# A change to a kernel

A Trainium2 kernel in Tile. Each change is traced through the code before it is run; then its result is given, and at the end why.

## The inputs

The reference program's inputs, by name, type and shape:

~~~text
x: float32 [2, 128, 64, 64]
L0_conv_ln1_w: float32 [128]
L0_conv_w_qkv: float32 [640, 128]
L0_conv_w_dw: float32 [640, 1, 3, 3]
L0_conv_temperature: float32 [4, 1, 1]
L0_conv_w_po: float32 [128, 128]
L0_conv_ln2_w: float32 [128]
L0_conv_w_proj: float32 [128, 128]
L0_conv_b_proj: float32 [128]
L1_conv_w2: float32 [128, 128, 1, 3]
L1_conv_p6w: float32 [1, 128, 7, 1]
L1_conv_w7: float32 [128, 1, 1, 5]
L1_conv_w8: float32 [128, 1, 5, 5]
L1_conv_p9w: float32 [1, 1, 7, 128]
L2_conv_kr_w: float32 [32, 32, 64, 33]
L2_conv_kr_x: float32 [32, 32, 64, 33]
L2_conv_kr_y: float32 [32, 32, 64, 33]
L2_conv_kr_z: float32 [32, 32, 64, 33]
L2_conv_ki_w: float32 [32, 32, 64, 33]
L2_conv_ki_x: float32 [32, 32, 64, 33]
L2_conv_ki_y: float32 [32, 32, 64, 33]
L2_conv_ki_z: float32 [32, 32, 64, 33]
L3_conv_wq: float32 [128, 128]
L3_conv_bq: float32 [128]
L3_conv_wk: float32 [128, 128]
L3_conv_bk: float32 [128]
L3_conv_wv: float32 [128, 128]
L3_conv_bv: float32 [128]
~~~

## The kernel

This version passes the check below. Parts that the changes do not touch are left out, as marked.

~~~python
import math
from contextlib import ExitStack
import numpy as np
import concourse.bass as bass
import concourse.tile as tile
from concourse import mybir
from concourse._compat import with_exitstack
F32 = mybir.dt.float32
AF = mybir.ActivationFunctionType
ALU = mybir.AluOpType
AX = mybir.AxisListType
PSUM = bass.MemoryType.PSUM
B, C, H, W = 2, 128, 64, 64
S = H * W
CH = 512
NCH = S // CH
ROWS = CH // W
NQT = S // 128
# ... lines 19 to 29 left out
    first = dict(k)
# ... lines 31 to 67 left out
    where, at, parts = {}, 0, []
    for name, a in blocks.items():
        full = np.zeros((128, a.shape[1]), np.float32)
# ... lines 71 to 86 left out
    for n, _ in enumerate(main):
        if n % every == every - 1:
            next(side, None)
    for _ in side:
        pass
def _group_stats(nc, pool, psum_tile, x, cst, eps_t):
    st = pool.tile([128, NCH, 6], F32, tag="gn_st", name="gn_st")
    for c in range(NCH):
        nc.vector.bn_stats(st[:, c, :], x[:, c * CH : (c + 1) * CH])
    mv = pool.tile([128, 2], F32, tag="gn_mv", name="gn_mv")
    nc.vector.bn_aggr(mv, st)
    pm = psum_tile()
    nc.tensor.matmul(pm[:, 0:1], cst["group"], mv[:, 0:1], start=True, stop=True)
    mean = pool.tile([128, 1], F32, tag="gn_mean", name="gn_mean")
    nc.vector.tensor_copy(mean, pm[:, 0:1])
    d = pool.tile([128, 1], F32, tag="gn_d", name="gn_d")
    nc.vector.tensor_sub(d, mv[:, 0:1], mean)
    e = pool.tile([128, 1], F32, tag="gn_e", name="gn_e")
    nc.vector.scalar_tensor_tensor(e, d, d, mv[:, 1:2], ALU.mult, ALU.add)
    pv = psum_tile()
    nc.tensor.matmul(pv[:, 0:1], cst["group"], e, start=True, stop=True)
    sd = pool.tile([128, 1], F32, tag="gn_sd", name="gn_sd")
    nc.scalar.activation(sd, pv[:, 0:1], AF.Sqrt, bias=eps_t)
    rstd = pool.tile([128, 1], F32, tag="gn_rstd", name="gn_rstd")
    nc.vector.reciprocal(rstd, sd)
    return mean, rstd
def _normalized(nc, out, x, mean, rstd):
    nc.vector.tensor_scalar(out, x, mean, rstd, ALU.subtract, ALU.mult)
# ... lines 115 to 123 left out
    pm = pool.tile([128, nh, NQT, NCH], F32, tag="max_part", name="max_part")
# ... lines 125 to 129 left out
                ps = ps_pool.tile([128, 2, CH], F32, tag="sp", name="ps_max")
# ... lines 131 to 143 left out
        pt = ps_pool.tile([128, 2, CH], F32, tag="sp", name="ps_maxt")
# ... lines 145 to 150 left out
def _attn_pass(nc, p_pool, ps_pool, acc_pool, blocks, q, k, values, hs, d, nh, done):
    waiting = []
    acc = [None]
    def multiply(qb, kt, p, w):
        if kt == 0 and p == 0:
            acc[0] = acc_pool.tile([128, CH], F32, tag="acc", name="ps_acc")
        for jj in range(2):
            r = hs * (p + jj)
            nc.tensor.matmul(
                acc[0][r : r + hs, :],
                values(kt, p + jj),
                w[:, jj, :],
                start=(kt == 0),
                stop=(kt == NQT - 1),
            )
        if kt == NQT - 1 and p + 2 == nh:
            done(qb, acc[0])
    for qb in range(NCH):
        qm = blocks[qb % len(blocks)]
        _own_rows(nc, qm, q, slice(qb * CH, (qb + 1) * CH), hs, d + 1, nh)
        for kt in range(NQT):
            for p in range(0, nh, 2):
                ps = ps_pool.tile([128, 2, CH], F32, tag="sp", name="ps_s")
# ... lines 174 to 183 left out
                waiting.append((qb, kt, p, w))
                if len(waiting) > 1:
                    multiply(*waiting.pop(0))
# ... lines 187 to 191 left out
def _layer0_general(ctx, tc, X, a, cst, eps5):
    nc = tc.nc
    HS, D, NH = 64, 32, 2
    one = ctx.enter_context(tc.tile_pool(name="l0_one", bufs=1))
    small = ctx.enter_context(tc.tile_pool(name="l0_small", bufs=2))
    spp = ctx.enter_context(tc.tile_pool(name="l0_sp", bufs=3, space=PSUM))
    accp = ctx.enter_context(tc.tile_pool(name="l0_acc", bufs=2, space=PSUM))
    def sp():
        return spp.tile([128, 2, CH], F32, tag="sp", name="ps_sp")
    def acc():
        return accp.tile([128, CH], F32, tag="acc", name="ps_acc")
    ident = cst["ident"]
    w_po = one.tile([128, 128], F32, name="w_po")
# ... lines 205 to 207 left out
    ln1 = _col(nc, one, a["L0_conv_ln1_w"], "ln1")
    ln2 = _col(nc, one, a["L0_conv_ln2_w"], "ln2")
    b_pr = _col(nc, one, a["L0_conv_b_proj"], "b_pr")
    temp = one.tile([128, 1], F32, name="temp")
# ... lines 212 to 215 left out
    wc = one.tile([128, 9, 5 * C], F32, name="wc")
    with tc.tile_pool(name="l0_w", bufs=2) as wp:
        w_qkv = wp.tile([128, 5 * C], F32, name="w_qkv", bufs=1)
        nc.sync.dma_start(w_qkv, a["L0_conv_w_qkv"])
        for t in range(9):
            w_dw = wp.tile([128, 5 * C], F32, name="w_dw")
# ... lines 222 to 225 left out
    vt = one.tile([128, NQT, 2, 3, 32], F32, name="vt")
# ... lines 227 to 233 left out
    def inverse_std(pool, y):
        pc = acc()
        nc.tensor.matmul(pc, cst["center"], y, start=True, stop=True)
        sq = pool.tile([128, CH], F32, tag="ch", name="sq")
        nc.scalar.activation(sq, pc, AF.Square)
        pv = acc()
        nc.tensor.matmul(pv, cst["mean"], sq, start=True, stop=True)
        sd = pool.tile([128, CH], F32, tag="ch", name="sd")
        nc.scalar.activation(sd, pv, AF.Sqrt, bias=eps5)
        r = pool.tile([128, CH], F32, tag="ch", name="r")
        nc.vector.reciprocal(r, sd)
        return r
    def convolved(xn, grp, c):
        ps = acc()
        out = ps.rearrange("p (h w) -> p h w", w=W)
        for t in range(9):
            nc.tensor.matmul(
                out,
                wc[:, t, grp * C : (grp + 1) * C],
                xn[:, c * ROWS + t // 3 : (c + 1) * ROWS + t // 3, t % 3 : t % 3 + W],
                start=(t == 0),
                stop=(t == 8),
            )
        return ps
    def top(t):
        return _max_pass(nc, small, spp, ident, max_blocks, qs[t], ks[t], HS, D, NH)
    def inverse_norm(pool, ss, name):
        n = pool.tile([128, 1], F32, tag=name, name=name)
        nc.vector.tensor_reduce(n, ss, AX.X, ALU.add)
        nc.scalar.activation(n, n, AF.Sqrt)
        nc.vector.tensor_scalar_max(n, n, 1e-12)
        nc.vector.reciprocal(n, n)
        return n
    for b in range(B):
        x = X[:, b, :]
        with tc.tile_pool(name="l0_xn", bufs=1) as xp, tc.tile_pool(name="l0_ch", bufs=5) as cp:
            mean, rstd = _group_stats(nc, small, acc, x, cst, eps5)
            xn = xp.tile([128, H + 2, W + 2], F32, name="xn")
# ... lines 272 to 276 left out
                g = cp.tile([128, CH], F32, tag="ch", name="g")
# ... lines 278 to 287 left out
            ss = small.tile([128, 4, NCH], F32, tag="ss", name="ss")
# ... lines 289 to 291 left out
                    junk = cp.tile([128, CH], F32, tag="ch", name="junk")
# ... lines 293 to 302 left out
            sc = small.tile([128, 1], F32, tag="sc", name="sc")
# ... lines 304 to 311 left out
            def channels_and_values():
                gram = sp()
                for c in range(NCH):
                    raw = cp.tile([128, 2, CH], F32, tag="ch2", name="raw", bufs=2)
                    for n, grp in ((0, 3), (1, 4)):
                        ps = convolved(xn, grp, c)
                        junk = cp.tile([128, CH], F32, tag="ch", name="junk")
# ... lines 319 to 321 left out
                    tok = cp.tile([128, 2, CH], F32, tag="ch2", name="tok", bufs=2)
# ... lines 323 to 343 left out
                g2 = small.tile([128, 128], F32, tag="g2", name="g2", bufs=1)
                nc.vector.tensor_scalar_mul(g2, gram[:, 0, :128], nk2)
                pt = sp()
# ... lines 347 to 358 left out
                a2 = small.tile([128, 128], F32, tag="a2", name="a2", bufs=1)
# ... lines 360 to 364 left out
                for c in range(NCH):
                    ps = convolved(xn, 2, c)
                    v = cp.tile([128, CH], F32, tag="ch", name="v")
                    nc.scalar.copy(v, ps)
                    yield
                    po = acc()
                    nc.tensor.matmul(po, a2, v, start=True, stop=True)
                    nc.scalar.copy(o[:, c * CH : (c + 1) * CH], po)
                    pt = sp()
# ... lines 374 to 384 left out
        with tc.tile_pool(name="l0_p", bufs=3) as pp, tc.tile_pool(name="l0_fin", bufs=5) as cp:
            q_blocks = _zero_blocks(nc, cp, 2, NH, CH, "q_block")
            def attend(t):
                def values(kt, j):
                    return vt[:, kt, t, j : j + 2, :].rearrange("p a d -> p (a d)")
                def done(qb, ac):
                    cols = slice(qb * CH, (qb + 1) * CH)
                    rec = cp.tile([128, CH], F32, tag="ch", name="rec")
# ... lines 393 to 396 left out
                    o1 = cp.tile([128, CH], F32, tag="ch", name="o1")
                    rows = slice(64 * t, 64 * t + 64)
# ... lines 399 to 411 left out
            for c in range(NCH):
                cols = slice(c * CH, (c + 1) * CH)
                ps = acc()
                nc.tensor.matmul(ps, w_po, o[:, cols], start=True, stop=True)
                y = cp.tile([128, CH], F32, tag="ch", name="y")
                nc.scalar.copy(y, ps)
                r = inverse_std(cp, y)
                yn = cp.tile([128, CH], F32, tag="ch", name="yn")
# ... lines 420 to 424 left out
def _layer1(ctx, tc, X, a, cst, eps5):
    nc = tc.nc
    one = ctx.enter_context(tc.tile_pool(name="l1_one", bufs=1))
    two = ctx.enter_context(tc.tile_pool(name="l1_two", bufs=2))
    psp = ctx.enter_context(tc.tile_pool(name="l1_ps", bufs=4, space=PSUM))
    pcp = ctx.enter_context(tc.tile_pool(name="l1_pc", bufs=1, space=PSUM))
    ident = cst["ident"]
    def bank():
        return psp.tile([128, CH], F32, tag="bank", name="ps_bank")
    w2 = one.tile([128, 3, C], F32, name="w2")
# ... lines 435 to 448 left out
    for b in range(B):
        x = X[:, b, :]
        xi = x.rearrange("p (h w) -> p h w", w=W)
        mean, rstd = _group_stats(nc, two, bank, x, cst, eps5)
# ... lines 453 to 463 left out
        for u in range(0, 32, 4):
# ... lines 465 to 467 left out
            pt = bank()
# ... lines 469 to 480 left out
        for c in range(NCH):
            ps = bank()
            pv = ps.rearrange("p (h w) -> p h w", w=W)
# ... lines 484 to 518 left out
        for c in range(NCH):
            ps = bank()
            pv = ps.rearrange("p (h w) -> p h w", w=W)
# ... lines 522 to 537 left out
            cols = slice(c * CH, (c + 1) * CH)
            nc.vector.tensor_add(x[:, cols], ps, x[:, cols])
@with_exitstack
def _layer2(ctx, tc, X, a, cst, src, eps5):
    nc = tc.nc
    one = ctx.enter_context(tc.tile_pool(name="l2_one", bufs=1))
    wpool = ctx.enter_context(tc.tile_pool(name="l2_w", bufs=3))
    two = ctx.enter_context(tc.tile_pool(name="l2_two", bufs=2))
    psp = ctx.enter_context(tc.tile_pool(name="l2_ps", bufs=2, space=PSUM))
    ident = cst["ident"]
# ... lines 548 to 551 left out
    for b in range(B):
        x = X[:, b, :]
        mean, rstd = _group_stats(nc, two, bank, x, cst, eps5)
        for w0 in range(0, W, 4):
# ... lines 556 to 559 left out
            pt = bank()
# ... lines 561 to 566 left out
            gt = two.tile([128, 256], F32, name="gt")
# ... lines 568 to 583 left out
    for f0 in range(0, H, FROWS):
# ... lines 585 to 599 left out
        for pair in range(0, FROWS, 2):
            e = two.tile([128, 2, FW, 4, B, 3], F32, name="e")
            for fl in range(2):
                fh = f0 + pair + fl
                m = min(fh, H - fh)
                for b in range(B):
                    pt = bank()
# ... lines 607 to 613 left out
                    yt = two.tile([128, CH], F32, name="yt")
# ... lines 615 to 647 left out
        for b in range(B):
            pt = bank()
# ... lines 650 to 660 left out
            pq = bank()
            for gq in range(FROWS):
                nc.tensor.matmul(
                    pq[:, gq * 128 : (gq + 1) * 128],
# ... lines 665 to 669 left out
            for gq in range(FROWS):
                fh = f0 + gq
                dst = z[:, b, :, :, min(fh, H - fh)].rearrange("p w c -> p c w")
                got = pq[:, gq * 128 : (gq + 1) * 128].rearrange("p (c w) -> p c w", c=2)
# ... lines 674 to 677 left out
    for b in range(B):
        xi = X[:, b, :].rearrange("p (h w) -> p h w", w=W)
        for w0 in range(0, W, 4):
            pt = bank()
            for i in range(4):
                nc.tensor.transpose(
                    pt[: 2 * FH, i * 128 : (i + 1) * 128],
                    z[:, b, w0 + i, :, :].rearrange("p c f -> p (c f)"),
                    ident,
                )
            zt = two.tile([2 * FH, 4, 128], F32, name="zt")
            nc.scalar.copy(zt.rearrange("p i c -> p (i c)"), pt[: 2 * FH, :])
            po = bank()
            for i in range(4):
                nc.tensor.matmul(
                    po[:, i * H : (i + 1) * H], zt[:, i, :], k["inv_h"], start=True, stop=True
                )
            dst = xi[:, :, w0 : w0 + 4].rearrange("p h w -> p w h")
            nc.vector.tensor_add(dst, po[:, : 4 * H].rearrange("p (w h) -> p w h", w=4), dst)
@with_exitstack
def _layer3_general(ctx, tc, X, a, cst, src, out, eps5):
    nc = tc.nc
    HS, D, NH = 32, 16, 4
    SCALE = 1.0 / math.sqrt(C)
    one = ctx.enter_context(tc.tile_pool(name="l3_one", bufs=1))
    qkp = ctx.enter_context(tc.tile_pool(name="l3_qk", bufs=2))
    two = ctx.enter_context(tc.tile_pool(name="l3_two", bufs=2))
    pp = ctx.enter_context(tc.tile_pool(name="l3_p", bufs=3))
    spp = ctx.enter_context(tc.tile_pool(name="l3_sp", bufs=3, space=PSUM))
    accp = ctx.enter_context(tc.tile_pool(name="l3_acc", bufs=2, space=PSUM))
    ident = cst["ident"]
    k3 = _load_consts(nc, one, src, 2)
    def sp():
        return spp.tile([128, 2, CH], F32, tag="sp", name="ps_sp")
# ... lines 712 to 722 left out
    nc.sync.dma_start(bv, a["L3_conv_bv"].to_broadcast([128, 192]))
    max_blocks = _zero_blocks(nc, one, 3, NH, 128, "max_block")
    q_blocks = _zero_blocks(nc, one, 2, NH, CH, "q_block")
    def normalized(b):
        x = X[:, b, :]
        mean, rstd = _group_stats(nc, two, lambda: sp()[:, 0, :], x, cst, eps5)
        g = one.tile([128, S], F32, tag="g", name="g")
        for c in range(NCH):
            cols = slice(c * CH, (c + 1) * CH)
            _normalized(nc, g[:, cols], x[:, cols], mean, rstd)
        return g
    def queries_keys(g, t):
        q = qkp.tile([128, S], F32, tag="q", name="q")
        k = qkp.tile([128, S], F32, tag="k", name="k")
        for c in range(NCH):
            cols = slice(c * CH, (c + 1) * CH)
            ps = sp()
            nc.tensor.matmul(ps[:, 0, :], wq[:, t, :], g[:, cols], start=True, stop=True)
            nc.tensor.matmul(ps[:, 1, :], wk[:, t, :], g[:, cols], start=True, stop=True)
            nc.vector.tensor_scalar(
                q[:, cols], ps[:, 0, :], bq[:, t : t + 1], SCALE, ALU.add, ALU.mult
            )
            nc.vector.tensor_scalar_add(k[:, cols], ps[:, 1, :], bk[:, t : t + 1])
        return q, k
    def all_values(g):
        vt = one.tile([128, NQT, 4, 3, 16], F32, tag="vt", name="vt")
        for kt in range(0, NQT, 4):
            ps = sp()
            for i in range(4):
                got = ps[:, i // 2, (i % 2) * 192 : (i % 2 + 1) * 192]
                nc.tensor.matmul(
                    got, g[:, (kt + i) * 128 : (kt + i + 1) * 128], wv, start=True, stop=True
                )
            for i in range(4):
                got = ps[:, i // 2, (i % 2) * 192 : (i % 2 + 1) * 192]
                to = vt[:, kt + i].rearrange("p g a d -> p (g a d)")
                nc.vector.tensor_add(to, got, bv)
        return vt
    def attend(b, t, q, k, vt):
        rows = slice(64 * t, 64 * t + 64)
        def values(kt, j):
            i = j % 2
            return vt[:, kt, 2 * t + j // 2, i : i + 2, :].rearrange("p a d -> p (a d)")
        def done(qb, ac):
            cols = slice(qb * CH, (qb + 1) * CH)
            u = two.tile([128, CH], F32, tag="ch", name="u", bufs=4)
            nc.vector.tensor_copy(u, ac)
            ps = sp()
            nc.tensor.matmul(ps[rows, 0, :], k3["sel_out"], u, start=True, stop=True)
            nc.tensor.matmul(ps[rows, 1, :], k3["sel_sum"], u, start=True, stop=True)
            rec = two.tile([128, CH], F32, tag="ch", name="rec", bufs=4)
            nc.vector.reciprocal(rec[rows, :], ps[rows, 1, :])
            o = two.tile([128, CH], F32, tag="ch", name="o", bufs=4)
            nc.vector.tensor_mul(o[rows, :], ps[rows, 0, :], rec[rows, :])
            nc.vector.tensor_add(o[rows, :], o[rows, :], X[rows, b, cols])
            nc.sync.dma_start(out[b, rows, cols], o[rows, :])
        return _attn_pass(
            nc, pp, spp, accp, q_blocks, q, k, values, HS, D, NH, done
        )
    def top(q, k):
        return _max_pass(nc, two, spp, ident, max_blocks, q, k, HS, D, NH)
    g = normalized(0)
    qk = [queries_keys(g, 0)]
    for _ in top(*qk[0]):
        pass
    for b in range(B):
        vt = all_values(g)
        qk.append(queries_keys(g, 1))
        _weave(attend(b, 0, *qk[-2], vt), top(*qk[-1]), 1)
        if b + 1 < B:
            g = normalized(b + 1)
            qk.append(queries_keys(g, 0))
            _weave(attend(b, 1, *qk[-2], vt), top(*qk[-1]), 1)
        else:
            for _ in attend(b, 1, *qk[-1], vt):
                pass
LIMIT = 60.0
def _attn_four(nc, p_pool, ps_pool, q, k, multiply):
    waiting = []
    for qb in range(NCH):
        for kt in range(NQT):
            ps = [ps_pool.tile([128, 2, CH], F32, tag="sp", name="ps_s") for _ in range(2)]
            for j in range(4):
                rows = slice(32 * j, 32 * j + 32)
                nc.tensor.matmul(
                    ps[j // 2][:, j % 2, :],
                    k[rows, kt * 128 : (kt + 1) * 128],
                    q[rows, qb * CH : (qb + 1) * CH],
                    start=True,
                    stop=True,
                )
            w = []
            for p in range(2):
                w.append(p_pool.tile([128, 2, CH], F32, tag="weights", name="weights"))
                nc.scalar.activation(w[p], ps[p], AF.Exp)
            waiting.append((qb, kt, w))
            if len(waiting) > 1:
                multiply(*waiting.pop(0))
            yield
    for x in waiting:
        multiply(*x)
    yield
def _all_ones_blocks(nc, pool):
    t = pool.tile([128, 128], F32, name="head_sum")
    nc.gpsimd.memset(t, 0.0)
# ... lines 828 to 839 stand in the diff
    def sp():
        return spp.tile([128, 2, CH], F32, tag="sp", name="ps_sp")
# ... lines 842 to 847 stand in the diff
    nc.sync.dma_start(w_pr, a["L0_conv_w_proj"])
    ln1 = _col(nc, one, a["L0_conv_ln1_w"], "ln1")
    ln2 = _col(nc, one, a["L0_conv_ln2_w"], "ln2")
    b_pr = _col(nc, one, a["L0_conv_b_proj"], "b_pr")
    temp = one.tile([128, 1], F32, name="temp")
    for h in range(4):
        nc.sync.dma_start(
# ... lines 855 to 970 stand in the diff
            nc.vector.tensor_scalar(
                lg[hh, :], pt[hh, 0, hh], nq2[hh, :], temp[hh, :], ALU.mult, ALU.mult
            )
        nm = small.tile([128, 1], F32, tag="nm2", name="nm2")
        nc.vector.tensor_reduce(nm, lg, AX.X, ALU.max, negate=True)
        sm = small.tile([128, 1], F32, tag="sm2", name="sm2")
        nc.scalar.activation(lg, lg, AF.Exp, bias=nm, accum_out=sm)
        nc.vector.reciprocal(sm, sm)
        a2 = small.tile([128, 128], F32, tag="a2", name="a2", bufs=1)
        nc.gpsimd.memset(a2, 0.0)
# ... lines 981 to 1038 stand in the diff
    SCALE = 1.0 / math.sqrt(C)
    one = ctx.enter_context(tc.tile_pool(name="f3_one", bufs=1))
    qkp = ctx.enter_context(tc.tile_pool(name="f3_qk", bufs=2))
    two = ctx.enter_context(tc.tile_pool(name="f3_two", bufs=2))
    pp = ctx.enter_context(tc.tile_pool(name="f3_p", bufs=6))
    spp = ctx.enter_context(tc.tile_pool(name="f3_sp", bufs=3, space=PSUM))
    accp = ctx.enter_context(tc.tile_pool(name="f3_acc", bufs=2, space=PSUM))
    k3 = _load_consts(nc, one, src, 2)
    def sp():
        return spp.tile([128, 2, CH], F32, tag="sp", name="ps_sp")
    wq = one.tile([128, 2, 128], F32, name="wq")
    nc.sync.dma_start(wq, a["L3_conv_wq"])
    wk = one.tile([128, 2, 128], F32, name="wk")
    nc.sync.dma_start(wk, a["L3_conv_wk"])
    wv = one.tile([128, 192], F32, name="wv")
    nc.sync.dma_start(wv, a["L3_conv_wv"])
    bq = one.tile([128, 2], F32, name="bq")
    nc.sync.dma_start(bq, a["L3_conv_bq"])
    bk = one.tile([128, 2], F32, name="bk")
    nc.sync.dma_start(bk, a["L3_conv_bk"])
    bv = one.tile([128, 192], F32, name="bv")
    nc.sync.dma_start(bv, a["L3_conv_bv"].to_broadcast([128, 192]))
    head_sum = _all_ones_blocks(nc, one)
    def normalized(b):
        x = X[:, b, :]
        mean, rstd = _group_stats(nc, two, lambda: sp()[:, 0, :], x, cst, eps5)
        g = one.tile([128, S], F32, tag="g", name="g")
        for c in range(NCH):
            cols = slice(c * CH, (c + 1) * CH)
            _normalized(nc, g[:, cols], x[:, cols], mean, rstd)
        return g
    def queries_keys(g, b, t):
        q = qkp.tile([128, S], F32, tag="q", name="q")
        k = qkp.tile([128, S], F32, tag="k", name="k")
        for c in range(NCH):
            cols = slice(c * CH, (c + 1) * CH)
            ps = sp()
            nc.tensor.matmul(ps[:, 0, :], wq[:, t, :], g[:, cols], start=True, stop=True)
            nc.tensor.matmul(ps[:, 1, :], wk[:, t, :], g[:, cols], start=True, stop=True)
            nc.vector.tensor_scalar(
                q[:, cols], ps[:, 0, :], bq[:, t : t + 1], SCALE, ALU.add, ALU.mult
            )
            nc.vector.tensor_scalar_add(k[:, cols], ps[:, 1, :], bk[:, t : t + 1])
        mq = two.tile([128, 1], F32, tag="mq", name="mq")
        nc.vector.tensor_reduce(mq, q, AX.X, ALU.max, apply_absolute_value=True)
        mk = two.tile([128, 1], F32, tag="mk", name="mk")
        nc.vector.tensor_reduce(mk, k, AX.X, ALU.max, apply_absolute_value=True)
        nc.vector.tensor_mul(mq, mq, mk)
        ps = sp()
        nc.tensor.matmul(ps[:, 0, 0:1], head_sum, mq, start=True, stop=True)
        n = 1 + 2 * b + t
        nc.vector.tensor_copy(worst[:, n : n + 1], ps[:, 0, 0:1])
        return q, k
    def all_values(g):
        vt = one.tile([128, NQT, 4, 3, 16], F32, tag="vt", name="vt")
        for kt in range(0, NQT, 4):
            ps = sp()
            for i in range(4):
                got = ps[:, i // 2, (i % 2) * 192 : (i % 2 + 1) * 192]
                nc.tensor.matmul(
                    got, g[:, (kt + i) * 128 : (kt + i + 1) * 128], wv, start=True, stop=True
                )
            for i in range(4):
                got = ps[:, i // 2, (i % 2) * 192 : (i % 2 + 1) * 192]
                to = vt[:, kt + i].rearrange("p g a d -> p (g a d)")
                nc.vector.tensor_add(to, got, bv)
        return vt
    def attend(b, t, q, k, vt):
        rows = slice(64 * t, 64 * t + 64)
        acc = [None]
        def multiply(qb, kt, w):
            if kt == 0:
                acc[0] = accp.tile([128, CH], F32, tag="acc", name="ps_acc")
            for j in range(4):
                i = j % 2
                nc.tensor.matmul(
                    acc[0][32 * j : 32 * j + 32, :],
                    vt[:, kt, 2 * t + j // 2, i : i + 2, :].rearrange("p a d -> p (a d)"),
                    w[j // 2][:, i, :],
                    start=(kt == 0),
                    stop=(kt == NQT - 1),
                )
            if kt == NQT - 1:
                done(qb, acc[0])
        def done(qb, ac):
            cols = slice(qb * CH, (qb + 1) * CH)
            u = two.tile([128, CH], F32, tag="ch", name="u", bufs=4)
            nc.vector.tensor_copy(u, ac)
            ps = sp()
            nc.tensor.matmul(ps[rows, 0, :], k3["sel_out"], u, start=True, stop=True)
            nc.tensor.matmul(ps[rows, 1, :], k3["sel_sum"], u, start=True, stop=True)
            rec = two.tile([128, CH], F32, tag="ch", name="rec", bufs=4)
            nc.vector.reciprocal(rec[rows, :], ps[rows, 1, :])
            o = two.tile([128, CH], F32, tag="ch", name="o", bufs=4)
            nc.vector.tensor_mul(o[rows, :], ps[rows, 0, :], rec[rows, :])
            nc.vector.tensor_add(o[rows, :], o[rows, :], X[rows, b, cols])
            nc.sync.dma_start(out[b, rows, cols], o[rows, :])
        return _attn_four(nc, pp, spp, q, k, multiply)
    for b in range(B):
        g = normalized(b)
        vt = all_values(g)
        for t in range(2):
            q, k = queries_keys(g, b, t)
            for _ in attend(b, t, q, k, vt):
                pass
def _inputs(tc, keep, a):
    nc = tc.nc
    X = keep.tile([128, B, S], F32, name="X")
    for b in range(B):
        for i in range(4):
            cols = slice(i * (S // 4), (i + 1) * (S // 4))
            nc.sync.dma_start(X[:, b, cols], a["x"][b, :, cols])
    cst = _load_consts(nc, keep, a["consts0"], 0)
    eps5 = keep.tile([128, 1], F32, name="eps5")
    nc.vector.memset(eps5, 1e-5)
    return X, cst, eps5
@with_exitstack
def _general(ctx, tc, a, out):
    keep = ctx.enter_context(tc.tile_pool(name="g_keep", bufs=1))
    X, cst, eps5 = _inputs(tc, keep, a)
    _layer0_general(tc, X, a, cst, eps5)
    _layer1(tc, X, a, cst, eps5)
    _layer2(tc, X, a, cst, a["consts1"], eps5)
    _layer3_general(tc, X, a, cst, a["consts2"], out, eps5)
@with_exitstack
def kernel_body(ctx, tc, a, out):
    nc = tc.nc
    flagp = ctx.enter_context(tc.tile_pool(name="flag", bufs=1))
    within = flagp.tile([1, 1], mybir.dt.int32, name="within")
    with tc.tile_pool(name="keep", bufs=1) as keep:
        X, cst, eps5 = _inputs(tc, keep, a)
        worst = keep.tile([128, 1 + 2 * B], F32, name="worst")
        _layer0(tc, X, a, cst, eps5, worst)
        _layer1(tc, X, a, cst, eps5)
        _layer2(tc, X, a, cst, a["consts1"], eps5)
        _layer3(tc, X, a, cst, a["consts2"], out, eps5, worst)
        with tc.tile_pool(name="flag_ps", bufs=1, space=PSUM) as fp:
            most = keep.tile([128, 1], F32, name="most")
            nc.vector.tensor_reduce(most, worst, AX.X, ALU.max)
            pt = fp.tile([1, 128], F32, name="ps_most")
            nc.tensor.transpose(pt, most, cst["ident"])
            top = keep.tile([1, 1], F32, name="top")
            nc.vector.tensor_reduce(top, pt, AX.X, ALU.max)
# ... lines 1182 to 1185 left out
def _laid_out(inputs):
    get = {k: np.asarray(v) for k, v in inputs.items()}
    a = {"x": get["x"].reshape(B, C, S)}
# ... lines 1189 to 1191 left out
    for k in ("w_qkv", "w_po", "w_proj"):
        a[f"L0_conv_{k}"] = get[f"L0_conv_{k}"].T
    a["L0_conv_w_dw"] = get["L0_conv_w_dw"].reshape(5 * C, 9).T
    a["L1_conv_w2"] = get["L1_conv_w2"].reshape(C, C, 3).transpose(1, 2, 0)
    a["L1_conv_p6w"] = get["L1_conv_p6w"].reshape(C, 7)
    a["L1_conv_w7"] = get["L1_conv_w7"].reshape(C, 5)
    a["L1_conv_w8"] = get["L1_conv_w8"].reshape(C, 25)
    a["L1_conv_p9w"] = get["L1_conv_p9w"].reshape(1, 7 * C)
    for part in "ri":
        for n in "wxyz":
            a[f"L2_conv_k{part}_{n}"] = get[f"L2_conv_k{part}_{n}"]
    for n in "qk":
        w = np.zeros((C, 8, 32), np.float32)
        w[:, :, :16] = get[f"L3_conv_w{n}"].T.reshape(C, 8, 16)
        bias = np.zeros((8, 32), np.float32)
# ... lines 1207 to 1212 left out
    bias = np.ones((4, 3, 16), np.float32)
    bias[:, ::2] = get["L3_conv_bv"].reshape(4, 2, 16)
    a["L3_conv_wv"], a["L3_conv_bv"] = w.reshape(C, 192), bias.reshape(1, 192)
    for i, (array, _) in enumerate(_CONSTS):
# ... lines 1217 to 1233 left out
~~~

## The check

Each version is built for the chip and then run in the instruction-level simulator with its race detector on. The run must end, and the outputs must be finite and agree with the reference within bounds. A version can fail by a data race, a semaphore race, a deadlock, NaN or inf, wrong values, a read of memory that it has not written, or a refusal by the build. The simulator fills memory that was never written with NaN and refuses most reads of bytes that still belong to an earlier tile. Tile gives a tile its slot at its first write; tiles of one tag take their slots in the order in which the code first writes them, while other ready work may be reordered; a deadlock over slots is found when the kernel is built.

## Change 1, to the kernel above

~~~diff
--- before.py
+++ after.py
@@ -828,12 +828,35 @@
     for j in range(4):
         nc.gpsimd.memset(t[32 * j : 32 * j + 32, 32 * j : 32 * j + 32], 1.0)
     return t
+BLOCKS = [(0, 16, 0, 15), (14, 16, 15, 14), (28, 16, 29, 14), (42, 16, 43, 14), (56, 8, 57, 7)]
+def _power(nc, pool, out, x, least, add, exponent):
+    nc.vector.tensor_scalar(out, x, least, add, ALU.max, ALU.add)
+    nc.gpsimd.tensor_tensor(out, out, exponent.to_broadcast(list(out.shape)), ALU.pow)
+def _group_stats_pow(nc, pool, psum_tile, x, cst, mhalf):
+    st = pool.tile([128, NCH, 6], F32, tag="gn_st", name="gn_st")
+    for c in range(NCH):
+        nc.vector.bn_stats(st[:, c, :], x[:, c * CH : (c + 1) * CH])
+    mv = pool.tile([128, 2], F32, tag="gn_mv", name="gn_mv")
+    nc.vector.bn_aggr(mv, st)
+    pm = psum_tile()
+    nc.tensor.matmul(pm[:, 0:1], cst["group"], mv[:, 0:1], start=True, stop=True)
+    mean = pool.tile([128, 1], F32, tag="gn_mean", name="gn_mean")
+    nc.vector.tensor_copy(mean, pm[:, 0:1])
+    d = pool.tile([128, 1], F32, tag="gn_d", name="gn_d")
+    nc.vector.tensor_sub(d, mv[:, 0:1], mean)
+    e = pool.tile([128, 1], F32, tag="gn_e", name="gn_e")
+    nc.vector.scalar_tensor_tensor(e, d, d, mv[:, 1:2], ALU.mult, ALU.add)
+    pv = psum_tile()
+    nc.tensor.matmul(pv[:, 0:1], cst["group"], e, start=True, stop=True)
+    rstd = pool.tile([128, 1], F32, tag="gn_rstd", name="gn_rstd")
+    _power(nc, pool, rstd, pv[:, 0:1], 0.0, 1e-5, mhalf)
+    return mean, rstd
 @with_exitstack
 def _layer0(ctx, tc, X, a, cst, eps5, worst):
     nc = tc.nc
     one = ctx.enter_context(tc.tile_pool(name="f0_one", bufs=1))
     small = ctx.enter_context(tc.tile_pool(name="f0_small", bufs=2))
-    cp = ctx.enter_context(tc.tile_pool(name="f0_ch", bufs=5))
+    cp = ctx.enter_context(tc.tile_pool(name="f0_ch", bufs=4))
     pp = ctx.enter_context(tc.tile_pool(name="f0_p", bufs=6))
     spp = ctx.enter_context(tc.tile_pool(name="f0_sp", bufs=3, space=PSUM))
     accp = ctx.enter_context(tc.tile_pool(name="f0_acc", bufs=2, space=PSUM))
@@ -842,6 +865,12 @@
     def acc():
         return accp.tile([128, CH], F32, tag="acc", name="ps_acc")
     ident = cst["ident"]
+    mhalf = one.tile([128, 1], F32, name="mhalf")
+    nc.vector.memset(mhalf, -0.5)
+    w_qkv = one.tile([128, 5 * C], F32, name="w_qkv")
+    nc.sync.dma_start(w_qkv, a["L0_conv_w_qkv"])
+    w_dw = one.tile([9, 5 * C], F32, name="w_dw")
+    nc.sync.dma_start(w_dw, a["L0_conv_w_dw"])
     w_po = one.tile([128, 128], F32, name="w_po")
     nc.sync.dma_start(w_po, a["L0_conv_w_po"])
     w_pr = one.tile([128, 128], F32, name="w_pr")
@@ -855,116 +884,199 @@
             temp[32 * h : 32 * h + 32, :], a["L0_conv_temperature"][h].to_broadcast([32, 1])
         )
     nc.vector.tensor_scalar_mul(worst[:, 0:1], temp, -32.0)
-    nc.vector.scalar_tensor_tensor(
-        worst[:, 0:1], temp, 32.0, worst[:, 0:1], ALU.mult, ALU.max
-    )
+    nc.vector.scalar_tensor_tensor(worst[:, 0:1], temp, 32.0, worst[:, 0:1], ALU.mult, ALU.max)
     ones = one.tile([128, 32], F32, name="ones")
     nc.gpsimd.memset(ones, 1.0)
-    wc = one.tile([128, 9, 5 * C], F32, name="wc")
-    with tc.tile_pool(name="f0_w", bufs=2) as wp:
-        w_qkv = wp.tile([128, 5 * C], F32, name="w_qkv", bufs=1)
-        nc.sync.dma_start(w_qkv, a["L0_conv_w_qkv"])
+    wd = one.tile([128, 5, 9], F32, name="wd")
+    pw = acc()
+    for g in range(5):
+        nc.tensor.transpose(pw[:, g * 9 : g * 9 + 9], w_dw[:, g * C : (g + 1) * C], ident[:9, :9])
+    nc.vector.tensor_copy(wd.rearrange("p g t -> p (g t)"), pw[:, :45])
+    dq = one.tile([128, 9, C], F32, name="dq")
+    for t in range(9):
+        nc.vector.tensor_scalar_mul(dq[:, t, :], ident, wd[:, 0, t : t + 1])
+    pads = [one.tile([128, 17, W + 2], F32, name=f"pad{i}") for i in range(4)]
+    for p in pads:
+        nc.gpsimd.memset(p, 0.0)
+    turn = [0]
+    q1 = one.tile([128, S], F32, name="q1")
+    k1 = one.tile([128, S], F32, name="k1")
+    v = one.tile([128, S], F32, name="v")
+    vt = one.tile([128, NQT, C], F32, name="vt")
+    xn = one.tile([128, S], F32, name="xn")
+    def pointwise(grp, blk):
+        a0, n, o0, _ = BLOCKS[blk]
+        pad = pads[turn[0] % len(pads)]
+        turn[0] += 1
+        ps = sp()
+        for i in range(0, n, ROWS):
+            nc.tensor.matmul(
+                ps[:, i // ROWS, :],
+                w_qkv[:, grp * C : (grp + 1) * C],
+                xn[:, (a0 + i) * W : (a0 + i + ROWS) * W],
+                start=True,
+                stop=True,
+            )
+        r0 = a0 - (o0 - 1)
+        if blk == 0:
+            nc.gpsimd.memset(pad[:, 0, :], 0.0)
+        if blk == len(BLOCKS) - 1:
+            nc.gpsimd.memset(pad[:, n, :], 0.0)
+        nc.scalar.copy(
+            pad[:, r0 : r0 + n, 1 : W + 1],
+            ps.rearrange("p k (h w) -> p (k h) w", w=W)[:, :n, :],
+        )
+        return pad
+    def depthwise(grp, blk, pad, out):
+        on = BLOCKS[blk][3]
         for t in range(9):
-            w_dw = wp.tile([128, 5 * C], F32, name="w_dw")
-            nc.scalar.dma_start(w_dw, a["L0_conv_w_dw"][t : t + 1, :].to_broadcast([128, 5 * C]))
-            nc.vector.tensor_mul(wc[:, t, :], w_qkv, w_dw)
-    def inverse_std(pool, y):
-        pc = acc()
-        nc.tensor.matmul(pc, cst["center"], y, start=True, stop=True)
-        sq = pool.tile([128, CH], F32, tag="ch", name="sq")
-        nc.scalar.activation(sq, pc, AF.Square)
-        pv = acc()
-        nc.tensor.matmul(pv, cst["mean"], sq, start=True, stop=True)
-        sd = pool.tile([128, CH], F32, tag="ch", name="sd")
-        nc.scalar.activation(sd, pv, AF.Sqrt, bias=eps5)
-        r = pool.tile([128, CH], F32, tag="ch", name="r")
-        nc.vector.reciprocal(r, sd)
-        return r
-    def convolved(xn, grp, c):
-        ps = acc()
-        out = ps.rearrange("p (h w) -> p h w", w=W)
-        for t in range(9):
-            nc.tensor.matmul(
-                out,
-                wc[:, t, grp * C : (grp + 1) * C],
-                xn[:, c * ROWS + t // 3 : (c + 1) * ROWS + t // 3, t % 3 : t % 3 + W],
-                start=(t == 0),
-                stop=(t == 8),
-            )
-        return ps
-    def inverse_norm(pool, ss, name):
-        n = pool.tile([128, 1], F32, tag=name, name=name)
+            win = pad[:, t // 3 : t // 3 + on, t % 3 : t % 3 + W]
+            if t == 0:
+                nc.vector.tensor_scalar_mul(out, win, wd[:, grp, 0:1])
+            else:
+                nc.vector.scalar_tensor_tensor(
+                    out, win, wd[:, grp, t : t + 1], out, ALU.mult, ALU.add
+                )
+            yield
+    def rows_of(t, blk):
+        _, _, o0, on = BLOCKS[blk]
+        return t[:, o0 * W : (o0 + on) * W].rearrange("p (h w) -> p h w", w=W)
+    def squares(t, at):
+        junk = cp.tile([128, 2 * CH], F32, tag="junk", name="junk", bufs=1)
+        n = t.free_size()
+        nc.scalar.activation(junk[:, :n], t, AF.Square, accum_out=at)
+    def inverse_norm(ss, name):
+        n = small.tile([128, 1], F32, tag=name, name=name)
         nc.vector.tensor_reduce(n, ss, AX.X, ALU.add)
-        nc.scalar.activation(n, n, AF.Sqrt)
-        nc.vector.tensor_scalar_max(n, n, 1e-12)
-        nc.vector.reciprocal(n, n)
+        _power(nc, small, n, n, 1e-24, 0.0, mhalf)
         return n
-    for b in range(B):
+    def layer_norm(y):
+        st = small.tile([128, 4, 6], F32, tag="ln_st", name="ln_st")
+        mv = small.tile([128, 4, 2], F32, tag="ln_mv", name="ln_mv")
+        for t in range(4):
+            nc.vector.bn_stats(st[:, t, :], y[:, t, :])
+        for t in range(4):
+            nc.vector.bn_aggr(mv[:, t, :], st[:, t, :])
+        r = small.tile([128, 4], F32, tag="ln_r", name="ln_r")
+        _power(nc, small, r, mv[:, :, 1], 0.0, 1e-5, mhalf)
+        out = cp.tile([128, 4, C], F32, tag="ch", name="ln_out")
+        nc.vector.tensor_mul(out, y, r.unsqueeze(2).to_broadcast([128, 4, C]))
+        return out
+    def normalize(b):
         x = X[:, b, :]
-        q1 = one.tile([128, S], F32, name="q1")
-        k1 = one.tile([128, S], F32, name="k1")
-        vt = one.tile([128, NQT, C], F32, name="vt")
-        o = one.tile([128, S], F32, name="o")
-        mean, rstd = _group_stats(nc, small, acc, x, cst, eps5)
-        xn = one.tile([128, H + 2, W + 2], F32, name="xn")
-        nc.gpsimd.memset(xn[:, 0, :], 0.0)
-        nc.gpsimd.memset(xn[:, H + 1, :], 0.0)
-        nc.gpsimd.memset(xn[:, 1 : H + 1, 0:1], 0.0)
-        nc.gpsimd.memset(xn[:, 1 : H + 1, W + 1 : W + 2], 0.0)
+        mean, rstd = _group_stats_pow(nc, small, acc, x, cst, mhalf)
+        yield
         for c in range(NCH):
+            cols = slice(c * CH, (c + 1) * CH)
             g = cp.tile([128, CH], F32, tag="ch", name="g")
-            _normalized(nc, g, x[:, c * CH : (c + 1) * CH], mean, rstd)
-            r = inverse_std(cp, g)
-            nc.vector.scalar_tensor_tensor(
-                xn[:, 1 + c * ROWS : 1 + (c + 1) * ROWS, 1 : W + 1],
-                g.rearrange("p (h w) -> p h w", w=W),
-                ln1,
-                r.rearrange("p (h w) -> p h w", w=W),
-                ALU.mult,
-                ALU.mult,
-            )
-        ss = small.tile([128, 4, NCH], F32, tag="ss", name="ss")
-        for n, to in ((0, q1), (1, k1)):
-            for c in range(NCH):
-                ps = convolved(xn, n, c)
-                junk = cp.tile([128, CH], F32, tag="ch", name="junk")
-                nc.scalar.activation(junk, ps, AF.Square, accum_out=ss[:, n, c : c + 1])
-                nc.vector.tensor_copy(to[:, c * CH : (c + 1) * CH], ps)
-        nq = inverse_norm(small, ss[:, 0, :], "nq1")
-        nk = inverse_norm(small, ss[:, 1, :], "nk1")
+            _normalized(nc, g, x[:, cols], mean, rstd)
+            ps = sp()
+            for t in range(4):
+                nc.tensor.transpose(
+                    ps[:, 0, t * 128 : (t + 1) * 128], g[:, t * 128 : (t + 1) * 128], ident
+                )
+            gt = layer_norm(ps[:, 0, :].rearrange("p (t c) -> p t c", t=4))
+            for t in range(4):
+                nc.tensor.transpose(ps[:, 1, t * 128 : (t + 1) * 128], gt[:, t, :], ident)
+            nc.scalar.mul(xn[:, cols], ps[:, 1, :], ln1)
+            yield
+    def queries_keys(ss):
+        for blk, (_, _, o0, on) in enumerate(BLOCKS):
+            pq = pointwise(0, blk)
+            pk = pointwise(1, blk)
+            for n, r0 in enumerate(range(0, on, ROWS)):
+                rn = min(ROWS, on - r0)
+                ps = acc()
+                for t in range(9):
+                    nc.tensor.matmul(
+                        ps[:, : rn * W].rearrange("p (h w) -> p h w", w=W),
+                        dq[:, t, :],
+                        pq[:, r0 + t // 3 : r0 + t // 3 + rn, t % 3 : t % 3 + W],
+                        start=(t == 0),
+                        stop=(t == 8),
+                    )
+                i = 2 * blk + n
+                squares(ps[:, : rn * W], ss[:, 0, i : i + 1])
+                nc.scalar.copy(q1[:, (o0 + r0) * W : (o0 + r0 + rn) * W], ps[:, : rn * W])
+            for _ in depthwise(1, blk, pk, rows_of(k1, blk)):
+                pass
+            squares(k1[:, o0 * W : (o0 + on) * W], ss[:, 1, blk : blk + 1])
+            yield
+    def scale_queries(ss):
+        nq = inverse_norm(ss[:, 0, : 2 * len(BLOCKS)], "nq1")
+        nk = inverse_norm(ss[:, 1, : len(BLOCKS)], "nk1")
         sc = small.tile([128, 1], F32, tag="sc", name="sc")
         nc.vector.scalar_tensor_tensor(sc, nq, nk, temp, ALU.mult, ALU.mult)
-        nc.vector.tensor_scalar_mul(q1, q1, sc)
-        gram = sp()
-        for c in range(NCH):
-            raw = cp.tile([128, 2, CH], F32, tag="ch2", name="raw", bufs=2)
-            for n, grp in ((0, 3), (1, 4)):
-                ps = convolved(xn, grp, c)
-                junk = cp.tile([128, CH], F32, tag="ch", name="junk")
-                nc.scalar.activation(junk, ps, AF.Square, accum_out=ss[:, 2 + n, c : c + 1])
-                nc.vector.tensor_copy(raw[:, n, :], ps)
-            tok = cp.tile([128, 2, CH], F32, tag="ch2", name="tok", bufs=2)
-            pt = sp()
+        for c in range(0, NCH, 2):
+            cols = slice(c * CH, (c + 2) * CH)
+            nc.vector.tensor_scalar_mul(q1[:, cols], q1[:, cols], sc)
+    ready = [0]
+    def values(blks):
+        for blk in blks:
+            pad = pointwise(2, blk)
+            yield from depthwise(2, blk, pad, rows_of(v, blk))
+            _, _, o0, on = BLOCKS[blk]
+            upto = (o0 + on) * W // 128
+            ps = sp()
+            first, n = ready[0], upto - ready[0]
+            for t in range(n):
+                nc.tensor.transpose(
+                    ps[:, t // 4, t % 4 * 128 : (t % 4 + 1) * 128],
+                    v[:, (first + t) * 128 : (first + t + 1) * 128],
+                    ident,
+                )
+            nc.scalar.copy(
+                vt[:, first:upto, :],
+                ps.rearrange("p k (t c) -> p (k t) c", c=C)[:, :n, :],
+            )
+            ready[0] = upto
+            yield
+    def channel_attention(ss, w2):
+        gram = small.tile([128, 128], F32, tag="gram", name="gram", bufs=1)
+        for blk, (_, _, o0, on) in enumerate(BLOCKS):
+            qk = cp.tile([128, 2, 15 * W], F32, tag="qk2", name="qk2", bufs=1)
             for n in range(2):
-                for t in range(4):
-                    nc.tensor.transpose(
-                        pt[:, n, t * 128 : (t + 1) * 128], raw[:, n, t * 128 : (t + 1) * 128], ident
+                pad = pointwise(3 + n, blk)
+                yield from depthwise(
+                    3 + n, blk, pad, qk[:, n, : on * W].rearrange("p (h w) -> p h w", w=W)
+                )
+                squares(qk[:, n, : on * W], ss[:, 2 + n, blk : blk + 1])
+            todo = [(t, min(128, on * W - t)) for t in range(0, on * W, 128)]
+            for t0 in range(0, len(todo), 4):
+                ps = sp()
+                some = todo[t0 : t0 + 4]
+                for n in range(2):
+                    for i, (t, m) in enumerate(some):
+                        nc.tensor.transpose(
+                            ps[:m, n, i * 128 : (i + 1) * 128], qk[:, n, t : t + m], ident
+                        )
+                tok = cp.tile([128, 2, CH], F32, tag="tok", name="tok", bufs=1)
+                full = sum(m == 128 for _, m in some)
+                if full:
+                    nc.scalar.copy(tok[:, :, : full * 128], ps[:, :, : full * 128])
+                for i, (t, m) in enumerate(some[full:], full):
+                    nc.scalar.copy(
+                        tok[:m, :, i * 128 : (i + 1) * 128], ps[:m, :, i * 128 : (i + 1) * 128]
                     )
-            nc.scalar.copy(tok, pt)
-            for t in range(4):
-                nc.tensor.matmul(
-                    gram[:, 0, :128],
-                    tok[:, 1, t * 128 : (t + 1) * 128],
-                    tok[:, 0, t * 128 : (t + 1) * 128],
-                    start=(c == 0 and t == 0),
-                    stop=(c == NCH - 1 and t == 3),
-                )
-        nq2 = inverse_norm(small, ss[:, 2, :], "nq2")
-        nk2 = inverse_norm(small, ss[:, 3, :], "nk2")
-        g2 = small.tile([128, 128], F32, tag="g2", name="g2", bufs=1)
-        nc.vector.tensor_scalar_mul(g2, gram[:, 0, :128], nk2)
+                pg = sp()
+                for i, (t, m) in enumerate(some):
+                    nc.tensor.matmul(
+                        pg[:, 0, :128],
+                        tok[:m, 1, i * 128 : (i + 1) * 128],
+                        tok[:m, 0, i * 128 : (i + 1) * 128],
+                        start=(i == 0),
+                        stop=(i == len(some) - 1),
+                    )
+                if blk == 0 and t0 == 0:
+                    nc.vector.tensor_copy(gram, pg[:, 0, :128])
+                else:
+                    nc.vector.tensor_add(gram, pg[:, 0, :128], gram)
+                yield
+        nq2 = inverse_norm(ss[:, 2, : len(BLOCKS)], "nq2")
+        nk2 = inverse_norm(ss[:, 3, : len(BLOCKS)], "nk2")
+        nc.vector.tensor_scalar_mul(gram, gram, nk2)
         pt = sp()
-        nc.tensor.transpose(pt[:, 0, :128], g2, ident)
+        nc.tensor.transpose(pt[:, 0, :128], gram, ident)
         lg = small.tile([128, 32], F32, tag="lg", name="lg")
         for h in range(4):
             hh = slice(32 * h, 32 * h + 32)
@@ -981,58 +1093,80 @@
         for h in range(4):
             hh = slice(32 * h, 32 * h + 32)
             nc.vector.tensor_scalar_mul(a2[hh, hh], lg[hh, :], sm[hh, :])
-        for c in range(NCH):
-            ps = convolved(xn, 2, c)
-            v = cp.tile([128, CH], F32, tag="ch", name="v")
-            nc.scalar.copy(v, ps)
-            po = acc()
-            nc.tensor.matmul(po, a2, v, start=True, stop=True)
-            nc.vector.tensor_copy(o[:, c * CH : (c + 1) * CH], po)
-            pt = sp()
-            for t in range(4):
-                nc.tensor.transpose(
-                    pt[:, 0, t * 128 : (t + 1) * 128], v[:, t * 128 : (t + 1) * 128], ident
-                )
-            nc.scalar.copy(
-                vt[:, 4 * c : 4 * c + 4, :], pt[:, 0, :].rearrange("p (t d) -> p t d", t=4)
-            )
-        accs = [None, None]
-        def multiply(qb, kt, w):
-            if kt == 0:
-                accs[:] = [acc(), acc()]
-            for n in range(2):
-                for j in range(4):
-                    rows = slice(32 * j, 32 * j + 32)
-                    nc.tensor.matmul(
-                        accs[n][rows, :],
-                        ones if n else vt[:, kt, rows],
-                        w[j // 2][:, j % 2, :],
-                        start=(kt == 0),
-                        stop=(kt == NQT - 1),
-                    )
-            if kt == NQT - 1:
-                cols = slice(qb * CH, (qb + 1) * CH)
-                u = cp.tile([128, CH], F32, tag="ch", name="u")
-                nc.vector.tensor_copy(u, accs[0])
-                rec = cp.tile([128, CH], F32, tag="ch", name="rec")
-                nc.vector.tensor_copy(rec, accs[1])
-                nc.vector.reciprocal(rec, rec)
-                nc.vector.tensor_mul(u, u, rec)
-                nc.vector.tensor_add(o[:, cols], o[:, cols], u)
-        for _ in _attn_four(nc, pp, spp, q1, k1, multiply):
-            pass
+        yield
+        pt = sp()
+        nc.tensor.transpose(pt[:, 0, :128], a2, ident)
+        a2t = small.tile([128, 128], F32, tag="a2t", name="a2t", bufs=1)
+        nc.vector.tensor_copy(a2t, pt[:, 0, :128])
+        nc.tensor.matmul(pt[:, 1, :128], a2t, w_po, start=True, stop=True)
+        nc.vector.tensor_copy(w2, pt[:, 1, :128])
+        yield
+    accs = [None, None]
+    def multiply(qb, kt, w):
+        assert kt < ready[0]
+        if kt == 0:
+            accs[:] = [acc(), acc()]
+        for n in range(2):
+            for j in range(4):
+                rows = slice(32 * j, 32 * j + 32)
+                nc.tensor.matmul(
+                    accs[n][rows, :],
+                    ones if n else vt[:, kt, rows],
+                    w[j // 2][:, j % 2, :],
+                    start=(kt == 0),
+                    stop=(kt == NQT - 1),
+                )
+        if kt == NQT - 1:
+            cols = slice(qb * CH, (qb + 1) * CH)
+            u = cp.tile([128, CH], F32, tag="ch", name="u")
+            nc.vector.tensor_copy(u, accs[0])
+            rec = cp.tile([128, CH], F32, tag="ch", name="rec")
+            nc.vector.tensor_copy(rec, accs[1])
+            nc.vector.reciprocal(rec, rec)
+            nc.vector.tensor_mul(q1[:, cols], u, rec)
+    def finish(b, w2):
+        x = X[:, b, :]
         for c in range(NCH):
             cols = slice(c * CH, (c + 1) * CH)
-            ps = acc()
-            nc.tensor.matmul(ps, w_po, o[:, cols], start=True, stop=True)
-            y = cp.tile([128, CH], F32, tag="ch", name="y")
-            nc.scalar.copy(y, ps)
-            r = inverse_std(cp, y)
+            ps = sp()
+            for t in range(4):
+                tok = slice(c * CH + t * 128, c * CH + (t + 1) * 128)
+                y = ps[:, 0, t * 128 : (t + 1) * 128]
+                nc.tensor.matmul(y, q1[:, tok], w_po, start=True, stop=False)
+                nc.tensor.matmul(y, v[:, tok], w2, start=False, stop=True)
+            yt = layer_norm(ps[:, 0, :].rearrange("p (t c) -> p t c", t=4))
+            for t in range(4):
+                nc.tensor.transpose(ps[:, 1, t * 128 : (t + 1) * 128], yt[:, t, :], ident)
             yn = cp.tile([128, CH], F32, tag="ch", name="yn")
-            nc.vector.scalar_tensor_tensor(yn, y, ln2, r, ALU.mult, ALU.mult)
+            nc.scalar.mul(yn, ps[:, 1, :], ln2)
             pz = acc()
             nc.tensor.matmul(pz, w_pr, yn, start=True, stop=True)
             nc.vector.scalar_tensor_tensor(x[:, cols], pz, b_pr, x[:, cols], ALU.add, ALU.add)
+            yield
+    def run(gen):
+        for _ in gen:
+            pass
+    def chain(*gens):
+        for g in gens:
+            yield from g
+    run(normalize(0))
+    for b in range(B):
+        ss = small.tile([128, 4, 2 * len(BLOCKS)], F32, tag="ss", name="ss")
+        w2 = small.tile([128, 128], F32, tag="w2", name="w2", bufs=1)
+        ready[0] = 0
+        run(queries_keys(ss))
+        scale_queries(ss)
+        run(values((0, 1)))
+        side = [values((2, 3, 4)), channel_attention(ss, w2)]
+        if b + 1 < B:
+            side.append(normalize(b + 1))
+        side = chain(*side)
+        for n, _ in enumerate(_attn_four(nc, pp, spp, q1, k1, multiply)):
+            next(side, None)
+            if n < 32:
+                next(side, None)
+        run(side)
+        run(finish(b, w2))
 @with_exitstack
 def _layer3(ctx, tc, X, a, cst, src, out, eps5, worst):
     nc = tc.nc
~~~

### Trace

1. The hunks, in order.
 - Helpers: adds `BLOCKS`, `_power` (VectorE, then GpSimd `pow`) and `_group_stats_pow`, which calls `psum_tile()` twice.
 - `_layer0` pools: `cp` goes from 5 to 4 buffers; `spp` (3 tiles of 2 banks) and `accp` (2 tiles of 1 bank) stay.
 - Constants: adds `mhalf`, resident `w_qkv`, and `w_dw` as `[9, 640]`.
 - Body: `wc` is replaced by `wd`, `dq`, four `pads`, and resident `q1`, `k1`, `v`, `vt`, `xn`. Adds `pointwise`, `depthwise`, `squares`, `layer_norm`, and the generators `normalize`, `queries_keys`, `values` and `channel_attention`, with tags `junk`, `qk2`, `tok`, `gram`.
 - Tail: `a2` is folded into `w2`; `multiply` now overwrites `q1`; `finish` is new. The driver interleaves a side chain with `_attn_four`.

2. Space. PSUM is 3×2 + 2 = 8 banks, exactly full. In SBUF, new `one` tiles: `w_qkv` 2560, `w_dw` 2560, `dq` 4608, pads 4×17×66×4 = 17952, five 16384-byte planes 81920, `wd` 180; about 109800. The old `wc`, `q1`, `k1`, `vt`, `o`, `xn` took 23040 + 65536 + 17424 = 106000, with 7680 more in `f0_w`. `cp` goes from 18432 to 8192 + 4096 + 7680 + 4096 = 24064. Net growth is small and the whole cannot be formed.

3. Block geometry. Block 0: `r0 = 0 - (-1) = 1`, rows 1..16 are filled, row 0 is zeroed, and windows reach 15 + 2 = 17 rows. Block 1: `r0 = 0`, 16 rows filled, 14 + 2 = 16 used. Block 4: 8 rows filled, row 8 zeroed, 7 + 2 = 9 used. Columns 0 and 65 stay zero from the first memset. Outputs 0–14, 15–28, 29–42, 43–56, 57–63 tile 64 rows. In block 4 `ps[:, 1, :]` is unwritten, but `[:, :n, :]` with n = 8 reads only the first bank.

4. Operands of `_power`. Its first instruction reads PSUM on VectorE, and `out` is in SBUF, so the GpSimd instruction touches no PSUM. `mhalf` is written by memset. In `layer_norm`, `mv[:, :, 1]` and `r` are both `[128, 4]`. Whether `ALU.pow` is accepted on GpSimd, the Trainium skill does not say.

5. Is every column of `ss` written before `scale_queries` reads `ss[:, 0, : 2 * len(BLOCKS)]`, columns 0..9? The writer is `squares(..., ss[:, 0, i : i + 1])` with `i = 2 * blk + n`. Block 0: `range(0, 15, 8)` gives columns 0, 1. Block 2 gives 4, 5. Block 4: `range(0, 7, 8)` gives only r0 = 0, column 8. Column 9 has no writer and `ss` gets no memset. The `tensor_reduce` therefore reads unwritten bytes. This is a real fault, met in simulation if the build ends.

6. `values`: after blocks 0 and 1, 29×64 = 1856, so `ready` is 14 (7 + 7). Block 2: 43×64/128 = 21; block 3: 28; block 4: 32. At most 7 transposes go into 8 places. Block 2 completes at the tenth side step, n = 4, so `assert kt < ready[0]` holds; later blocks arrive by n = 9 and 14, before kt 21 and 28.

7. Tokens in `channel_attention`. Block 0 has 960 columns: 8 pieces, the last of 64, in two chunks. The short piece is copied with `:m` and multiplied with `:m`, so no unwritten rows enter `pg`. `pg` is a separate tile per chunk and accumulates into `gram` in SBUF. Only `sp` tiles are taken here, no `acc`, so this part can run while `accs` is held.

8. When does `normalize(1)` start inside the b = 0 attention, and what does it need? Side steps before it: `values((2, 3, 4))` yields 3×(9 + 1) = 30. Each attention block yields 18 from two `depthwise` runs, plus chunks 2, 2, 2, 2, 1: 90 + 9 = 99. Two more yields follow, 131 in all. The driver takes two steps for n = 0..31 (64), then one per n. Step 132 falls at n = 32 + 67 = 99, which is qb = 3, kt = 3.

9. State of `acc` at n = 99. `_attn_four` lags by one: n = 96 runs `multiply(2, 31)`, n = 97 runs `multiply(3, 0)`, which executes `accs[:] = [acc(), acc()]` and writes both. n = 99 has run `multiply(3, 2)`. Both slots of `accp` now belong to qb 3. Their last readers are `nc.vector.tensor_copy(u, accs[0])` and `tensor_copy(rec, accs[1])`, under `kt == NQT - 1`, reached at n = 128.

10. Step 132 runs `_group_stats_pow(nc, small, acc, x, cst, mhalf)`: `pm = psum_tile()` and a matmul into it. This third `acc` tile has no slot until the n = 128 copies. Could the scheduler move the qb 3 work ahead of it? The matmuls into slots already held may be reordered, so the `acc` tag alone is not fatal. The question becomes what the remaining qb 3 work needs from the other tags.

11. At n = 100 `normalize` takes `g`, then `ps = sp()`, first written by a transpose of `g`. `g` needs `mean` and `rstd`, hence `pm` and `pv`. The next `ps_s` tiles, for n = 101 on, share tag `sp`, and within a tag first writes keep code order. So the scores for kt = 5..31 of qb 3 cannot take slots until `normalize`'s `ps` has one and is written. The cycle: `pm` waits for the `accs` release; that waits for `multiply(3, 31)`; that waits for weights from `ps_s` at n = 127; that waits behind `ps` of `normalize`; that waits for `g`, `rstd`, `pm`. Tag `ch` closes a second loop: `g` is first written before `u`, and `u` is what releases `accs[0]`.

12. Does the count leave a way out? A safe start would lie between `multiply(2, 31)` and `multiply(3, 0)`, only n = 96. The count gives 99, so both slots are held. Three `sp` buffers do not help, since order rather than number blocks.

13. Remaining places. `w2` with one buffer is rewritten for b = 1 after `finish(0)` in code. `multiply` writes `q1[:, cols]` after the score matmuls of that qb, tracked by Tile. `finish` pairs its start=True and start=False matmuls back to back, so no other group in the bank cuts in.

14. Weighing: two faults stand. The slot cycle over `acc`, `sp` and `ch` is independent of data and is met while the kernel is scheduled, at build. The unwritten `ss[:, 0, 9]` would show only in simulation, as an unwritten or NaN read. The forecast is a deadlock found when the kernel is built.

Verdict before the run: it deadlocks (chance of passing: 3 in 100).

### Result

The version deadlocked.

~~~text
DeadlockException: Deadlock detected!
Tile ps_acc_2894 (needed by I-2895, InstMatmult from kernel.py::842) is waiting for a slot of tag 'acc' of pool 'f0_acc' (bufs=2); all of that tag's slots are held by ps_acc_2804, ps_acc_2805.
If the tiles on a line above must be live at the same time, raise bufs= for their tag or give some of them another tag.
  line 1364, in kernel: with tile.TileContext(nc) as tc:
~~~

## Trying a fix

Steps 9 to 11 found this: `ps_acc_2894` is the `pm` of `normalize(1)`, and `ps_acc_2804`, `ps_acc_2805` are the `accs` pair of qb 3. The statistics need a tag with no long-lived holder, which `sp` is. Step 5's unwritten column 9 is mended too.

~~~diff
--- before.py
+++ after.py
@@ -965,5 +965,5 @@
     def normalize(b):
         x = X[:, b, :]
-        mean, rstd = _group_stats_pow(nc, small, acc, x, cst, mhalf)
+        mean, rstd = _group_stats_pow(nc, small, lambda: sp()[:, 0, :], x, cst, mhalf)
         yield
         for c in range(NCH):
@@ -1004,5 +1004,5 @@
             yield
     def scale_queries(ss):
-        nq = inverse_norm(ss[:, 0, : 2 * len(BLOCKS)], "nq1")
+        nq = inverse_norm(ss[:, 0, : 2 * len(BLOCKS) - 1], "nq1")
         nk = inverse_norm(ss[:, 1, : len(BLOCKS)], "nk1")
         sc = small.tile([128, 1], F32, tag="sc", name="sc")
~~~

With `sp`, `pm` and `pv` wait only for earlier `Exp` reads or side copies, and no side step keeps an `sp` tile across a yield. `g` then comes before `u` without needing `accs` released. PSUM stays at 8 banks. The query sum reads columns 0 to 8, all written. The remaining risks are the SBUF total, which includes left-out tiles, the untested GpSimd `pow`, and a fault that the build stop hid. A pass is likely. Chance of passing: 82 in 100.

The patched version passed the check.

The run confirms that the build ends and that the outputs pass the check; the patched version was not run on a chip. The patch cures the fault for the check and keeps the interleaving. It gives up the separate slots for the statistics, which now share the `sp` tag, in `normalize(0)` too, where `acc` was free. The `ss` edit mends a separate fault, and no run tested it alone.

## Why change 1 failed

The deciding rule comes from the stated check: tiles of one tag are first written in code order, so a helper's tile ahead of the loop's next tiles holds them back. Before the change, `_group_stats` ran in each batch with `acc` before that batch's `accs` was taken, and no side chain ran inside `_attn_four`.

The second rule comes from the check as well: a reduction may read only written columns.

On a chip. The build stops while the instructions are being ordered, so no program exists and nothing reaches a chip.

The trace in hindsight. The forecast was right, and for the real cause. Step 8 decided it by placing `normalize(1)` at n = 99; steps 9 to 11 closed the cycle. The recount gives the same 131 yields, n = 97, n = 99 and n = 128. Step 12 is too narrow in allowing only n = 96. A start at n = 95 would be free of this cycle too: `pm` would wait for `multiply(2, 31)`, whose scores and whose `u` both come in code before the first `ps` and `g` of `normalize`. The count of 99 misses both places, so the forecast does not change.

Step 5's second fault stands in the code. The failing build never reached that read, so no run showed it by itself. The patched version lacks it. Its pass also settles step 4's doubt about `ALU.pow` on GpSimd, and step 2's open space total, for this check only.

To carry over. When a side generator is interleaved with a loop that holds every slot of a tag across many trips, count the yields to find where each helper's first tile of that tag falls. Then check whether the release of the held slots depends on tiles queued behind that helper's tiles in any shared tag.
